# A change to a kernel

A Trainium2 kernel in raw Bass. Each change is traced through the code before it is run; then its result is given, and at the end why.

## The inputs

From the reference program:

~~~python
kernel_name = 'mk_flamingo_gated_d1_seqx_r4_17a505'
~~~

The reference program's inputs, by name, type and shape:

~~~text
x: float32 [8, 112, 256]
ctx_1024: float32 [8, 375, 256]
g_xattn: float32 [1]
g_ffn: float32 [1]
L0_ffn_gate_w: float32 [8, 256]
L0_ffn_gate_b: float32 [8]
L0_ffn_w1: float32 [8, 1024, 256]
L0_ffn_b1: float32 [8, 1024]
L0_ffn_w2: float32 [8, 256, 1024]
L0_ffn_b2: float32 [8, 256]
~~~

## The kernel

This version passes the check below. Parts that the changes do not touch are left out, as marked.

~~~python
from contextlib import ExitStack
import concourse.bass as bass
from concourse import mybir
P = 128
ALU = mybir.AluOpType
ACT = mybir.ActivationFunctionType
AX_X = mybir.AxisListType.X
F32 = mybir.dt.float32
BF16 = mybir.dt.bfloat16
I32 = mybir.dt.int32
U32 = mybir.dt.uint32
EPS = 1e-5
B, S, D = 8, 112, 256
CTX = 375
E, H = 8, 1024
TOKENS = B * S
KD, KH = D // P, H // P
CC, CR = 3, CTX // 3
# ... lines 19 to 25 stand in the diff
SMALL = KD * E + E + E * KH + 2
LEAST = -3.4e38
NOWHERE = 65536.0
def gated_cross_attention_moe(nc, x, ctx_rows, ctx_cols, small, w1t, w2t, b2, out):
    x2_dram = nc.dram_tensor("x2_rows", (TOKENS, ROW), F32, kind="Internal").ap()
    with ExitStack() as stack:
# ... lines 32 to 35 left out
        def sem(name):
            return stack.enter_context(nc.semaphore(name))
        w1 = sb("w1", [P, E, KD * H])
        w2 = sb("w2", [P, E, KH * D])
        b2b = sb("b2b", [P, E * D])
        smalls = sb("smalls", [P, SMALL])
        gw, gb = smalls[:, 0:KD * E], smalls[:, KD * E:(KD + 1) * E]
        b1, gates = smalls[:, (KD + 1) * E:SMALL - 2], smalls[:, SMALL - 2:SMALL]
        tg = sb("tg", [P, 2])
# ... lines 45 to 48 left out
        hidT = region[:, 2 * H:4 * H].rearrange("p (q k n) -> p q k n", q=2, k=KH)
        xg = region[:, 4 * H:4 * H + (E + 2) * ROW].rearrange("p (j n) -> p j n", j=E + 2)
# ... lines 51 to 54 left out
        pick_x = w1[:, E - 1, H:2 * H].rearrange("p (b n) -> p b n", b=B)
        xn = w1[:, E - 2, 0:2 * D].rearrange("p (q n) -> p q n", q=2)
        x2 = sb("x2", [P, B, ROW])
        xnT = sb("xnT", [P, 2, KD * S])
        xn2T = sb("xn2T", [P, 2, KD * S])
        pick_r0 = sb("pick_r0", [P, B, P], BF16)
        pick_e0 = sb("pick_e0", [P, B, 2, E], BF16)
        stats = sb("stats", [P, 6])
# ... lines 63 to 66 left out
        ident = sb("ident", [P, P])
        tri = sb("tri", [P, S], BF16)
        ones = sb("ones", [P, P], BF16)
        iota_r = sb("iota_r", [P, P], BF16)
        iota_e = sb("iota_e", [P, E])
        iota_k = sb("iota_k", [P, SLOTS])
        iota_b = sb("iota_b", [P, B])
        iota_j = sb("iota_j", [P, MAX_OVER])
        row_1 = sb("row_1", [P, 1])
        upto = sb("upto", [P, E, E])
        lg = sb("lg", [P, B, E])
        cand = sb("cand", [P, B, E])
        mx = sb("mx", [P, B])
        first = sb("first", [P, B])
        oh = sb("oh", [P, B, E], BF16)
        rk = sb("rk", [P, B, E])
        rank = sb("rank", [P, B])
        is_e0 = sb("is_e0", [P, B])
# ... lines 85 to 94 left out
        empty0 = sb("empty0", [P, E])
# ... lines 96 to 99 left out
        flags = sb("flags", [P, E, MAX_OVER])
# ... lines 101 to 103 left out
        before = sb("before", [P, MAX_OVER, E])
        before_n = sb("before_n", [P, MAX_OVER, E])
        ej = sb("ej", [P, MAX_OVER])
        sj = sb("sj", [P, MAX_OVER])
        cj = sb("cj", [P, MAX_OVER])
        ctrl = sb("ctrl", [P, 2 * MAX_OVER + 1], I32)
        banks = [ps(f"bank{i}", [P, 512]) for i in range(8)]
        xnT_ps, sc_ps, xg0_ps, at_ps, xn2T_ps, cnt_ps, lg_ps, rk_ps = banks
        tok0_ps, tok_ps = banks[0], banks[1]
# ... lines 113 to 118 stand in the diff
        cx_in = [sem("cx_in0"), sem("cx_in1")]
        w1_in = [sem("w1_in0"), sem("w1_in1")]
        w2_in = [sem("w2_in0"), sem("w2_in1")]
        pool_step = sem("pool_step")
        ident_ok, consts_ok = sem("ident_ok"), sem("consts_ok")
        tg_ok, veps_ok = sem("tg_ok"), sem("veps_ok")
        s1_ok, stats_ok, rstd_ok, xn_ok = sem("s1_ok"), sem("stats_ok"), sem("rstd_ok"), sem("xn_ok")
        xnT_done, xnT_ok = sem("xnT_done"), sem("xnT_ok")
        sc_done, gel_ok = sem("sc_done"), sem("gel_ok")
        at_done, x2_ok = sem("at_done"), sem("x2_ok")
        s2_ok, stats2_ok, rstd2_ok, xn2_ok = sem("s2_ok"), sem("stats2_ok"), sem("rstd2_ok"), sem("xn2_ok")
# ... lines 130 to 139 stand in the diff
        cnt_done, cnt_read = sem("cnt_done"), sem("cnt_read")
        first_in = [sem("first_in0"), sem("first_in1")]
        xg_in = [sem("xg_in0"), sem("xg_in1")]
        over_in = [sem("over_in0"), sem("over_in1")]
        over_idx = sem("over_idx")
        xgn_ok, xgT_done, xgT_ok = sem("xgn_ok"), sem("xgT_done"), sem("xgT_ok")
        h_done = sem("h_done")
        h0_ok, h1_ok = sem("h0_ok"), sem("h1_ok")
        hT_done = sem("hT_done")
        hTa_ok, hTd_ok = sem("hTa_ok"), sem("hTd_ok")
        y_done, base_ok, o_ok = sem("y_done"), sem("base_ok"), sem("o_ok")
        out_done = [sem("out_done0"), sem("out_done1")]
        block = stack.enter_context(nc.Block())
        @block.sync
        def _(sp):
# ... lines 155 to 158 left out
            def load_expert(e, q):
                sp.dma_start(w1[:, e, :], w1t[e]).then_inc(w1_in[q], 16)
                sp.dma_start(w2[:, e, :], w2t[e]).then_inc(w2_in[q], 16)
            def load_x(b, n):
                return sp.dma_start(x2[0:S, b:b + n, 0:D], x[b * S:(b + n) * S].rearrange("(b p) d -> p b d", p=S))
            load_x(0, 1).then_inc(x_in[0], 16)
            load_context(0, 0)
            load_x(2, 2).then_inc(x_in[2], 16)
            load_context(1, 1)
            load_x(4, 4).then_inc(x_in[3], 16)
# ... lines 169 to 193 left out
        def _(pool):
            pool.memset(ident[:], 0.0).then_inc(pool_step, 1)
# ... lines 196 to 221 left out
            def inverse_std(v):
                pool.tensor_tensor(v[:, 3:4], v[:, 1:2], eps[0:S, :], ALU.add).then_inc(veps_ok, 1)
# ... lines 224 to 226 left out
            def of_x(b):
                pool.wait_ge(stats_ok, b + 1)
# ... lines 229 to 231 left out
            for b in range(B):
                pool.wait_ge(stats2_ok, b + 1)
                inverse_std(x2[0:S, b, MEAN:]).then_inc(rstd2_ok, 1)
# ... lines 235 to 246 left out
            for e in (1, 0):
                gather(xg[:, e, :], from_row0[:, e:e + 1]).then_inc(first_in[e], 16)
            for e in range(2, E):
                if e >= 4:
                    pool.wait_ge(xg_in[e % 2], 16 * (e // 2 - 1))
                gather(xg[:, e, :], from_row0[:, e:e + 1]).then_inc(xg_in[e % 2], 16)
            pool.wait_ge(ctrl_ok, 1)
            pool.wait_ge(rows_ok, 1)
            n_over = pool.value_load(ctrl[0:1, 2 * MAX_OVER:2 * MAX_OVER + 1], min_val=0, max_val=MAX_OVER)
            def over_gather(m):
                q = m % 2
                col = pool.value_load(ctrl[0:1, MAX_OVER + m:MAX_OVER + m + 1], min_val=0, max_val=SLOTS - 1)
                pool.tensor_copy(from_over[:, q:q + 1], from_row[:, bass.ds(col, 1)]).then_inc(over_idx, 1)
                pool.tensor_copy(to_over[:, q:q + 1], to_row[:, bass.ds(col, 1)]).then_inc(over_idx, 1)
                pool.wait_ge(over_idx, 2 * (m + 1))
                gather(xg[:, E + q, :], from_over[:, q:q + 1]).then_inc(over_in[q], 16)
            for m in range(2):
                with pool.If(n_over > m):
                    over_gather(m)
            pool.wait_ge(to_rows0_ok, 1)
# ... lines 267 to 285 stand in the diff
                act.wait_ge(xnT_done, b + 1)
                act.activation(xnT[:, b % 2, :], xnT_ps[:, 0:KD * S], ACT.Copy).then_inc(xnT_ok, 1)
            def gelu(b):
                act.wait_ge(sc_done, b + 1)
                if b >= 2:
                    act.wait_ge(at_done, b - 1)
                act.activation(gel[0:CR, b % 2, :], sc_ps[0:CR, 0:CC * S], ACT.Gelu_apprx_tanh).then_inc(gel_ok, 1)
            def xn2T_copy(b):
                act.wait_ge(rstd2_ok, b + 1)
                act.dma_start(x2_dram[b * S:(b + 1) * S, :], x2[0:S, b, :]).then_inc(x2_stored, 16)
                act.wait_ge(xn2T_done, b + 1)
                act.activation(xn2T[:, b % 2, :], xn2T_ps[:, 0:KD * S], ACT.Copy).then_inc(xn2T_ok, 1)
# ... lines 298 to 308 stand in the diff
                if b + 2 < B:
                    xnT_copy(b + 2)
                if b == B - 1:
                    expert_0(0, 3)
                if b >= 1:
# ... lines 314 to 316 left out
            def xgT_copy(j, q, turned=xgT_ps):
                act.wait_ge(xgT_done, j + 1)
                act.activation(xgT[:, q, :], turned[:, 0:D], ACT.Copy).then_inc(xgT_ok, 1)
            def relu(j, q, e, later=True):
                if later:
                    act.wait_ge(y_done, j - 1)
                for k in (0, 2):
                    act.wait_ge(hT_done, 4 * j + k + 1)
                    for r in range(2):
                        act.activation(hidT[:, q, 2 * k + r, :], hT_ps[k][:, r * P:(r + 1) * P], ACT.Relu,
                                       bias=b1[:, bass.ds(e * KH + 2 * k + r, 1)]).then_inc(hTa_ok, 1)
            xgT_copy(0, 0, xg0_ps)
            for j in range(2):
                relu(j, j, j, later=False)
                xgT_copy(j + 1, 1 - j)
            with act.Fori(1, E // 2 - 1) as t:
                for q in range(2):
                    j = 2 * t + q
                    relu(j, q, j)
                    xgT_copy(j + 1, 1 - q)
            relu(E - 2, 0, E - 2)
            xgT_copy(E - 1, 1)
            relu(E - 1, 1, E - 1)
            def h0_copy(m, q):
                act.wait_ge(h_done, 2 * m + 1)
                act.activation(hid[:, q, 0:H // 2], h_ps[0][:], ACT.Copy).then_inc(h0_ok, 1)
            act.wait_ge(ctrl_ok, 1)
            n_over = act.value_load(ctrl[0:1, 2 * MAX_OVER:2 * MAX_OVER + 1], min_val=0, max_val=MAX_OVER)
            with act.If(n_over > 0):
# ... lines 346 to 359 stand in the diff
                dve.wait_ge(x_in[b if b < 2 else 2 + b // 4], 16)
                if b >= 2:
                    dve.wait_ge(xn_ok, b - 1)
                dve.bn_stats(stats[0:S, :], x2[0:S, b, 0:D]).then_inc(s1_ok, 1)
                dve.wait_ge(s1_ok, b + 1)
                dve.bn_aggr(mv[0:S, b % 2, 0:2], stats[0:S, :]).then_inc(stats_ok, 1)
            def norm_x(b):
                if b >= 2:
                    dve.wait_ge(xnT_done, b - 1)
# ... lines 369 to 434 stand in the diff
                residual(b)
# ... lines 436 to 472 stand in the diff
            def step(instruction):
                instruction.then_inc(dve_step, 1)
                steps[0] += 1
                dve.wait_ge(dve_step, steps[0])
            dve.wait_ge(cnt_done, 1)
            for c in range(MAX_OVER):
                last = dve.tensor_scalar(flags[:, :, c], cnt_ps[:, 0:E], float(P * (c + 1)), None, ALU.is_gt)
            last.then_inc(cnt_read, 1)
            dve.wait_ge(cnt_read, 1)
            step(dve.tensor_reduce(over[:], flags[:], AX_X, ALU.add))
            step(dve.tensor_tensor(cum2[:], upto[:], over[:].unsqueeze(1).to_broadcast([P, E, E]), ALU.mult))
            step(dve.tensor_reduce(cum[:], cum2[:], AX_X, ALU.add))
            step(dve.tensor_tensor(before[:], cum[:].unsqueeze(1).to_broadcast([P, MAX_OVER, E]),
                                   iota_j[:].unsqueeze(2).to_broadcast([P, MAX_OVER, E]), ALU.is_le))
# ... lines 487 to 495 left out
            dve.tensor_copy(ctrl[:, 2 * MAX_OVER:2 * MAX_OVER + 1], cum[:, E - 1:E]).then_inc(ctrl_ok, 1)
            def over_picks():
# ... lines 498 to 510 left out
                dve.tensor_scalar(pick_k[0:S, :, 0:SLOTS], pick_k[0:S, :, 0:SLOTS], row_1[0:S, 0:1], None,
                                  ALU.mult).then_inc(picks_ok, 1)
            def over_table():
                dve.wait_ge(tok_done, 1)
                step(dve.tensor_copy(id1[:], tok_ps[:, 0:SLOTS]))
                dve.scalar_tensor_tensor(out=id1[:], in0=tok_ps[:, SLOTS:2 * SLOTS], scalar=float(S), in1=id1[:],
                                         op0=ALU.mult, op1=ALU.add).then_inc(tok_read, 1)
# ... lines 518 to 520 left out
                dve.scalar_tensor_tensor(out=to_row[:], in0=id1[:], scalar=-1.0, in1=empty[:], op0=ALU.add,
                                         op1=ALU.add).then_inc(rows_ok, 1)
            def norm_block(j, q, rows, later=True):
                if later:
                    dve.wait_ge(xgT_done, j - 1)
                dve.tensor_scalar(xgn[:, q, :], rows[:, 0:D], rows[:, MEAN:MEAN + 1], rows[:, RSTD:RSTD + 1],
                                  ALU.subtract, ALU.mult).then_inc(xgn_ok, 1)
            def relu_pair(j, q, e, k):
                dve.wait_ge(hT_done, 4 * j + k + 1)
                for r in range(2):
                    dve.tensor_scalar(hidT[:, q, 2 * k + r, :], hT_ps[k][:, r * P:(r + 1) * P],
                                      b1[:, bass.ds(e * KH + 2 * k + r, 1)], 0.0, ALU.add,
                                      ALU.max).then_inc(hTd_ok, 1)
            def relu(j, q, e):
                dve.wait_ge(y_done, j - 1)
                for k in (1, 3):
                    relu_pair(j, q, e, k)
# ... lines 538 to 547 stand in the diff
            norm_block(1, 1, xg[:, 1, :], later=False)
            relu_pair(0, 0, 0, 3)
            over_picks()
            dve.wait_ge(first_in[0], 16)
            dve.wait_ge(b2_in, 16)
            bias_2(0, xg[:, 0, :])
            finish(0, xg[:, 0, :])
            dve.wait_ge(xg_in[0], 16)
            norm_block(2, 0, xg[:, 2, :], later=False)
# ... lines 557 to 559 left out
            with dve.Fori(0, E // 2 - 2) as t:
# ... lines 561 to 571 left out
            bias_2(E - 3, xg[:, E - 3, :])
            finish(E - 3, xg[:, E - 3, :])
            n_over = dve.value_load(ctrl[0:1, 2 * MAX_OVER:2 * MAX_OVER + 1], min_val=0, max_val=MAX_OVER)
            with dve.If(n_over > 0):
                dve.wait_ge(over_in[0], 16)
                norm_block(E, 0, xg[:, E, :])
            relu(E - 1, 1, E - 1)
            bias_2(E - 2, xg[:, E - 2, :])
            finish(E - 2, xg[:, E - 2, :])
            def h1_copy(m, q):
                dve.wait_ge(h_done, 2 * m + 2)
                dve.tensor_copy(hid[:, q, H // 2:H], h_ps[1][:]).then_inc(h1_ok, 1)
            with dve.If(n_over > 0):
                h1_copy(0, 0)
# ... lines 586 to 608 stand in the diff
            def scores(b):
                pe.wait_ge(xnT_ok, b + 1)
                pe.wait_ge(cxT_in[b % 2], 16 * (b // 2 + 1))
                if b >= 1:
                    pe.wait_ge(gel_ok, b)
                for c in range(CC):
                    for k in range(KD):
                        mm = pe.matmul(sc_ps[0:CR, c * S:(c + 1) * S],
                                       cxT[:, b, k * CTX + c * CR:k * CTX + (c + 1) * CR],
                                       xnT[:, b % 2, k * S:(k + 1) * S], start=(k == 0), stop=(k == KD - 1))
                mm.then_inc(sc_done, 1)
            def attend(b):
# ... lines 621 to 624 left out
                for c in range(CC):
                    mm = pe.matmul(at_ps[0:S, 0:D], gel[0:CR, b % 2, c * S:(c + 1) * S],
                                   cx[0:CR, b, c * D:(c + 1) * D], start=(c == 0), stop=(c == CC - 1))
                mm.then_inc(at_done, 1)
            def turn_xn2(b):
                pe.wait_ge(xn2_ok, b + 1)
                if b >= 1:
                    pe.wait_ge(xn2T_ok, b)
                for k in range(KD):
                    mm = pe.transpose(xn2T_ps[:, k * S:(k + 1) * S], xn2[0:S, b, k * P:(k + 1) * P],
                                      ident[0:S, 0:S])
                mm.then_inc(xn2T_done, 1)
            def logits(b):
                pe.wait_ge(xn2T_ok, b + 1)
                if b >= 3:
                    pe.wait_ge(lg_read, b - 2)
                for k in range(KD):
                    mm = pe.matmul(lg_ps[0:S, b * E:(b + 1) * E], xn2T[:, b % 2, k * S:(k + 1) * S],
                                   gw[:, k * E:(k + 1) * E], start=(k == 0), stop=(k == KD - 1))
                mm.then_inc(lg_done, 1)
            flat = oh[0:S].rearrange("p b e -> p (b e)")
            def same_batch(b, n, **flags):
                return pe.matmul(rk_ps[0:S, b * E:(b + n) * E], tri[0:S, :], flat[:, b * E:(b + n) * E], **flags)
            def batches_before(b, n, shift, **flags):
                to = max(b, shift)
                return pe.matmul(rk_ps[0:S, to * E:(b + n) * E], ones[0:S, 0:S],
                                 flat[:, (to - shift) * E:(b + n - shift) * E], **flags)
            def rank_sums(b, n):
                same_batch(b, n, start=True, stop=False)
                for shift in range(1, b + n):
                    mm = batches_before(b, n, shift, start=False, stop=(shift == b + n - 1))
                mm.then_inc(rk_done, 1)
            def first_block(b):
                for k in range(KD):
                    mm = pe.matmul(xg0_ps[:, k * P:(k + 1) * P], xn2[0:S, b, k * P:(k + 1) * P], pick_x[0:S, b, :],
                                   start=(b == 0 and k == 0), stop=(b == B - 1 and k == KD - 1))
                return mm
            def tokens(b):
                for n in range(2):
# ... lines 664 to 675 stand in the diff
                    scores(b + 1)
                if b + 2 < B:
                    turn_xn(b + 2)
                attend(b)
                if b >= 2:
                    logits(b - 2)
                if 1 <= b < B - 1:
                    turn_xn2(b - 1)
                if b == 5:
                    pe.wait_ge(consts_ok, 8)
                    pe.wait_ge(oh_ok, 1)
                    rank_sums(0, 3)
# ... lines 688 to 709 stand in the diff
                pe.wait_ge(last_pick_x_ok, b - 5)
# ... lines 711 to 717 stand in the diff
            for b in range(B):
                mm = pe.matmul(cnt_ps[:, 0:E], ones[0:S, :], oh[0:S, b, :], start=(b == 0), stop=(b == B - 1))
            mm.then_inc(cnt_done, 1)
            def turn_block(j, q):
                pe.wait_ge(xgn_ok, j)
                for k in range(KD):
                    mm = pe.transpose(xgT_ps[:, k * P:(k + 1) * P], xgn[:, q, k * P:(k + 1) * P], ident[:])
                mm.then_inc(xgT_done, 1)
            def up(e):
                pe.wait_ge(xgT_ok, e + 1)
                pe.wait_ge(w1_in[e % 2], 16 * (e // 2 + 1))
                for part in range(KH):
                    k = part // 2
                    if part % 2 == 0 and e >= 1:
                        pe.wait_ge((hTa_ok, hTd_ok)[k % 2], 4 * (e - 1) + k // 2 * 2 + 2)
                    if part == KH - 2 and e == 0:
                        pe.wait_ge(cnt_read, 1)
                    for n in range(KD):
                        mm = pe.matmul(hT_ps[k][:, part % 2 * P:(part % 2 + 1) * P],
                                       w1[:, e, n * H + part * P:n * H + (part + 1) * P],
# ... lines 738 to 747 stand in the diff
            up(0)
            pe.wait_ge(w2_in[0], 16)
            down(0, 0, 0, range(0, KH - 2))
            turn_block(1, 1)
            down(0, 0, 0, range(KH - 2, KH))
            up(1)
            turn_block(2, 0)
            pe.wait_ge(picks_ok, 1)
            for b in range(B):
                mm = pe.matmul(tok_ps[:, 0:2 * SLOTS], pick_r[0:S, b, :], pick_k[0:S, b, :],
                               start=(b == 0), stop=(b == B - 1))
            mm.then_inc(tok_done, 1)
            for e in range(1, E - 2):
# ... lines 761 to 763 left out
                pe.wait_ge(o_ok, e)
                down(e, e % 2, e)
            def up_over(m, q, e, later=True):
                pe.wait_ge(xgT_ok, E + m + 1)
                for n, read in enumerate((h0_ok, h1_ok)):
                    if later:
                        pe.wait_ge(read, m)
                    for k in range(KD):
                        mm = pe.matmul(h_ps[n][:], xgT[:, q, k * P:(k + 1) * P],
                                       w1[:, e, k * H + n * 512:k * H + (n + 1) * 512],
                                       start=(k == 0), stop=(k == KD - 1))
                    mm.then_inc(h_done, 1)
            def turn_hidden(m, q):
                pe.wait_ge(h0_ok, m + 1)
                pe.wait_ge(h1_ok, m + 1)
                pe.wait_ge(hTa_ok, 4 * (E + m))
                pe.wait_ge(hTd_ok, 4 * (E + m))
                for k in range(KH // 2):
                    for r in range(2):
                        mm = pe.transpose(hT_ps[k][:, r * P:(r + 1) * P],
                                          hid[:, q, (2 * k + r) * P:(2 * k + r + 1) * P], ident[:])
                    mm.then_inc(hT_done, 1)
            pe.wait_ge(ctrl_ok, 1)
            n_over = pe.value_load(ctrl[0:1, 2 * MAX_OVER:2 * MAX_OVER + 1], min_val=0, max_val=MAX_OVER)
            up(E - 1)
            with pe.If(n_over > 0):
                turn_block(E, 0)
            pe.wait_ge(w2_in[0], 16 * E // 2)
            pe.wait_ge(o_ok, E - 2)
            down(E - 2, 0, E - 2)
            with pe.If(n_over > 0):
                pe.wait_ge(tok_read, 1)
                up_over(0, 0, pe.value_load(ctrl[0:1, 0:1], min_val=0, max_val=E - 1), later=False)
            pe.wait_ge(w2_in[1], 16 * E // 2)
            pe.wait_ge(o_ok, E - 1)
            down(E - 1, 1, E - 1, range(0, KH // 2))
# ... lines 800 to 817 stand in the diff
    from concourse.bass_utils import run_bass_kernel_spmd
    arrays = {
        "x": np.ascontiguousarray(x).reshape(TOKENS, D),
        "ctx_rows": np.ascontiguousarray(ctx_1024),
        "ctx_cols": np.ascontiguousarray(
            np.asarray(ctx_1024).transpose(0, 2, 1).reshape(B, KD, P, CTX).transpose(0, 2, 1, 3)).reshape(B, P, KD * CTX),
        "small": np.ascontiguousarray(np.concatenate([
            np.asarray(L0_ffn_gate_w).reshape(E, KD, P).transpose(2, 1, 0).reshape(P, KD * E),
            np.tile(np.asarray(L0_ffn_gate_b), (P, 1)),
            np.asarray(L0_ffn_b1).reshape(E, KH, P).transpose(2, 0, 1).reshape(P, E * KH),
# ... lines 828 to 841 left out
~~~

## The check

Each version is built for the chip and then run in the instruction-level simulator with its race detector on. The run must end, and the outputs must be finite and agree with the reference within bounds. A version can fail by a data race, a semaphore race, a deadlock, NaN or inf, wrong values, a read of memory that it has not written, or a refusal by the build. The simulator fills memory that was never written with NaN and refuses most reads of bytes that still belong to an earlier tile.

## Change 1, to the kernel above

~~~diff
--- before.py
+++ after.py
@@ -19,7 +19,7 @@
 ROW = D + 4
 MEAN, VAR, RSTD, VEPS = D, D + 1, D + 2, D + 3
 CHUNKS = TOKENS // P
-WARM = 19
+WARM = 16
 AHEAD = 4
 MAX_OVER = CHUNKS - 1
 SLOTS = CHUNKS * E
@@ -113,6 +113,7 @@
         h_ps = banks[0:2]
         hT_ps = banks[2:6]
         y_ps, xgT_ps = banks[6], banks[7]
+        y_over_ps = banks[7]
         x_in = [sem("x_in0"), sem("x_in1"), sem("x_in2"), sem("x_in4")]
         small_in, b2_in = sem("small_in"), sem("b2_in")
         cxT_in = [sem("cxT_in0"), sem("cxT_in1")]
@@ -130,10 +131,11 @@
         xn2T_done, xn2T_ok, lg_done = sem("xn2T_done"), sem("xn2T_ok"), sem("lg_done")
         x2_stored = sem("x2_stored")
         dve_step = sem("dve_step")
-        route_step, lg_read, oh_ok = sem("route_step"), sem("lg_read"), sem("oh_ok")
+        lg_read, route_step, cand_ok = sem("lg_read"), sem("route_step"), sem("cand_ok")
+        first_ok, oh_ok, is_e0_ok, empty0_ok = sem("first_ok"), sem("oh_ok"), sem("is_e0_ok"), sem("empty0_ok")
         rk_done, rank_read, rank_ok = sem("rk_done"), sem("rank_read"), sem("rank_ok")
         pick_x_ok, picks0_ok = sem("pick_x_ok"), sem("picks0_ok")
-        last_pick_x_ok, last_picks0_ok = sem("last_pick_x_ok"), sem("last_picks0_ok")
+        last_pick_x_ok, placed = sem("last_pick_x_ok"), sem("placed")
         tok0_done, rows0_ok, to_rows0_ok = sem("tok0_done"), sem("rows0_ok"), sem("to_rows0_ok")
         picks_ok, tok_done, tok_read = sem("picks_ok"), sem("tok_done"), sem("tok_read")
         rows_ok, ctrl_ok = sem("rows_ok"), sem("ctrl_ok")
@@ -267,19 +269,22 @@
             for e in range(E):
                 pool.wait_ge(o_ok, e + 1)
                 scatter(xg[:, e, 0:D], to_row0[:, e:e + 1]).then_inc(out_done[0], 16)
-            for m in range(MAX_OVER):
+            def over_scatter(m):
                 with pool.If(n_over > m):
                     pool.wait_ge(o_ok, E + 1 + m)
                     scatter(xg[:, E + m % 2, 0:D], to_over[:, m % 2:m % 2 + 1]).then_inc(out_done[1], 16)
                     pool.wait_ge(out_done[1], 16 * (m + 1))
-                if m + 2 < MAX_OVER:
-                    with pool.If(n_over > m + 2):
-                        over_gather(m + 2)
+                    if m + 2 < MAX_OVER:
+                        with pool.If(n_over > m + 2):
+                            over_gather(m + 2)
+                    if m + 1 < MAX_OVER:
+                        over_scatter(m + 1)
+            over_scatter(0)
             pool.wait_ge(out_done[0], 16 * E)
         @block.scalar
         def _(act):
+            act.dma_start(x2[0:S, 1, 0:D], x[S:2 * S]).then_inc(x_in[1], 16)
             act.dma_start(smalls[:], small).then_inc(small_in, 16)
-            act.dma_start(x2[0:S, 1, 0:D], x[S:2 * S]).then_inc(x_in[1], 16)
             act.wait_ge(small_in, 16)
             act.activation(tg[:], gates, ACT.Tanh).then_inc(tg_ok, 1)
             def xnT_copy(b):
@@ -298,11 +303,12 @@
             def expert_0(first_b, n):
                 for b in range(first_b, first_b + n):
                     act.wait_ge(picks0_ok, b + 1)
+                    act.wait_ge(is_e0_ok, max(1, b - 1))
                     act.activation(pick_x[0:S, b, :], pick_r0[0:S, b, :], ACT.Copy,
                                    scale=is_e0[0:S, b:b + 1]).then_inc(pick_x_ok, 1)
             xnT_copy(0)
+            xnT_copy(1)
             gelu(0)
-            xnT_copy(1)
             for b in range(B):
                 if b + 1 < B:
                     gelu(b + 1)
@@ -346,14 +352,17 @@
                 xgT_copy(E, 0)
                 h0_copy(0, 0)
                 relu(E, 0, act.value_load(ctrl[0:1, 0:1], min_val=0, max_val=E - 1))
-            with act.Fori(0, MAX_OVER // 2) as t:
-                for q in range(2):
-                    m = 2 * t + q
-                    with act.If(n_over > m + 1):
-                        xgT_copy(E + m + 1, 1 - q)
-                        h0_copy(m + 1, 1 - q)
-                        e = act.value_load(ctrl[0:1, bass.ds(m + 1, 1)], min_val=0, max_val=E - 1)
-                        relu(E + m + 1, 1 - q, e)
+            def next_over(m, q):
+                xgT_copy(E + m + 1, 1 - q)
+                h0_copy(m + 1, 1 - q)
+                e = act.value_load(ctrl[0:1, bass.ds(m + 1, 1)], min_val=0, max_val=E - 1)
+                relu(E + m + 1, 1 - q, e)
+            with act.If(n_over > 1):
+                next_over(0, 0)
+                with act.Fori(0, MAX_OVER // 2) as t:
+                    for r in range(2):
+                        with act.If(n_over > 2 * t + 2 + r):
+                            next_over(2 * t + 1 + r, 1 - r)
         @block.vector
         def _(dve):
             def stats_x(b):
@@ -369,66 +378,97 @@
                 dve.wait_ge(rstd_ok, b + 1)
                 dve.tensor_scalar(xn[0:S, b % 2, :], x2[0:S, b, 0:D], mv[0:S, b % 2, 0:1], mv[0:S, b % 2, 2:3],
                                   ALU.subtract, ALU.mult).then_inc(xn_ok, 1)
-            def residual(b):
+            def add_attention(b):
                 dve.wait_ge(at_done, b + 1)
                 dve.scalar_tensor_tensor(out=x2[0:S, b, 0:D], in0=at_ps[0:S, 0:D], scalar=tg[0:S, 0:1],
                                          in1=x2[0:S, b, 0:D], op0=ALU.mult, op1=ALU.add).then_inc(x2_ok, 1)
+            def stats_x2(b):
                 dve.wait_ge(x2_ok, b + 1)
                 dve.bn_stats(stats2[0:S, :], x2[0:S, b, 0:D]).then_inc(s2_ok, 1)
+            def join_x2(b):
                 dve.wait_ge(s2_ok, b + 1)
                 dve.bn_aggr(x2[0:S, b, MEAN:MEAN + 2], stats2[0:S, :]).then_inc(stats2_ok, 1)
+            def residual(b):
+                add_attention(b)
+                stats_x2(b)
+                join_x2(b)
             def norm_x2(b):
                 dve.wait_ge(rstd2_ok, b + 1)
                 dve.tensor_scalar(xn2[0:S, b, :], x2[0:S, b, 0:D], x2[0:S, b, MEAN:MEAN + 1],
                                   x2[0:S, b, RSTD:RSTD + 1], ALU.subtract, ALU.mult).then_inc(xn2_ok, 1)
-            routed = [0]
-            def link(instruction):
-                instruction.then_inc(route_step, 1)
-                routed[0] += 1
-                dve.wait_ge(route_step, routed[0])
-            def choose(b, n, winners):
-                link(winners)
-                link(dve.tensor_reduce(first[0:S, b:b + n], cand[0:S, b:b + n], AX_X, ALU.max))
+            def largest(b):
+                dve.wait_ge(lg_done, b + 1)
+                dve.tensor_tensor_reduce(out=lg[0:S, b, :], in0=lg_ps[0:S, b * E:(b + 1) * E], in1=gb[0:S, :],
+                                         scale=1.0, scalar=LEAST, op0=ALU.add, op1=ALU.max,
+                                         accum_out=mx[0:S, b:b + 1]).then_inc(lg_read, 1)
+            def candidates(b, group):
+                dve.wait_ge(lg_read, group)
+                dve.scalar_tensor_tensor(out=cand[0:S, b, :], in0=lg[0:S, b, :], scalar=mx[0:S, b:b + 1],
+                                         in1=iota_e[0:S, :], op0=ALU.is_equal, op1=ALU.mult).then_inc(cand_ok, 1)
+            def first_one(b, n, group):
+                dve.wait_ge(cand_ok, group)
+                dve.tensor_reduce(first[0:S, b:b + n], cand[0:S, b:b + n], AX_X, ALU.max).then_inc(first_ok, 1)
+            def one_hot(b, n, group):
+                dve.wait_ge(first_ok, group)
                 dve.tensor_tensor(oh[0:S, b:b + n], iota_e[0:S, :].unsqueeze(1).to_broadcast([S, n, E]),
                                   first[0:S, b:b + n].unsqueeze(2).to_broadcast([S, n, E]),
                                   ALU.is_equal).then_inc(oh_ok, 1)
-                dve.tensor_scalar(is_e0[0:S, b:b + n], first[0:S, b:b + n], float(E), None, ALU.is_equal)
-            reads = [0]
-            def read_logits(instruction):
-                instruction.then_inc(lg_read, 1)
-                reads[0] += 1
-                dve.wait_ge(lg_read, reads[0])
-            def route_group(b, n):
-                dve.wait_ge(lg_done, b + n)
-                read_logits(dve.tensor_tensor(lg[0:S, b:b + n],
-                                              lg_ps[0:S, b * E:(b + n) * E].rearrange("p (b e) -> p b e", b=n),
-                                              gb[0:S, :].unsqueeze(1).to_broadcast([S, n, E]), ALU.add))
-                link(dve.tensor_reduce(mx[0:S, b:b + n], lg[0:S, b:b + n], AX_X, ALU.max))
-                link(dve.tensor_tensor(cand[0:S, b:b + n], lg[0:S, b:b + n],
-                                       mx[0:S, b:b + n].unsqueeze(2).to_broadcast([S, n, E]), ALU.is_equal))
-                choose(b, n, dve.tensor_tensor(cand[0:S, b:b + n], cand[0:S, b:b + n],
-                                               iota_e[0:S, :].unsqueeze(1).to_broadcast([S, n, E]), ALU.mult))
+                dve.tensor_scalar(is_e0[0:S, b:b + n], first[0:S, b:b + n], float(E), None,
+                                  ALU.is_equal).then_inc(is_e0_ok, 1)
+            def route_group():
+                b, n = 0, 3
+                dve.wait_ge(lg_done, n)
+                dve.tensor_tensor(lg[0:S, b:b + n],
+                                  lg_ps[0:S, b * E:(b + n) * E].rearrange("p (b e) -> p b e", b=n),
+                                  gb[0:S, :].unsqueeze(1).to_broadcast([S, n, E]), ALU.add).then_inc(lg_read, 1)
+                dve.wait_ge(lg_read, 1)
+                dve.tensor_reduce(mx[0:S, b:b + n], lg[0:S, b:b + n], AX_X, ALU.max).then_inc(route_step, 1)
+                dve.wait_ge(route_step, 1)
+                dve.tensor_tensor(cand[0:S, b:b + n], lg[0:S, b:b + n],
+                                  mx[0:S, b:b + n].unsqueeze(2).to_broadcast([S, n, E]),
+                                  ALU.is_equal).then_inc(route_step, 1)
+                dve.wait_ge(route_step, 2)
+                dve.tensor_tensor(cand[0:S, b:b + n], cand[0:S, b:b + n],
+                                  iota_e[0:S, :].unsqueeze(1).to_broadcast([S, n, E]), ALU.mult).then_inc(cand_ok, 1)
+                first_one(b, n, 1)
+                one_hot(b, n, 1)
             def route(b):
-                dve.wait_ge(lg_done, b + 1)
-                read_logits(dve.tensor_tensor_reduce(out=lg[0:S, b, :], in0=lg_ps[0:S, b * E:(b + 1) * E],
-                                                     in1=gb[0:S, :], scale=1.0, scalar=LEAST, op0=ALU.add,
-                                                     op1=ALU.max, accum_out=mx[0:S, b:b + 1]))
-                choose(b, 1, dve.scalar_tensor_tensor(out=cand[0:S, b, :], in0=lg[0:S, b, :], scalar=mx[0:S, b:b + 1],
-                                                      in1=iota_e[0:S, :], op0=ALU.is_equal, op1=ALU.mult))
-            def ranks(b, n, group):
+                largest(b)
+                candidates(b, b - 1)
+                first_one(b, 1, b - 1)
+                one_hot(b, 1, b - 1)
+            def own_count(b, n, group):
                 dve.wait_ge(rk_done, group)
                 dve.tensor_tensor(rk[0:S, b:b + n], rk_ps[0:S, b * E:(b + n) * E].rearrange("p (b e) -> p b e", b=n),
                                   oh[0:S, b:b + n], ALU.mult).then_inc(rank_read, 1)
+            def rank_of(b, n, group):
                 dve.wait_ge(rank_read, group)
                 dve.tensor_reduce(rank[0:S, b:b + n], rk[0:S, b:b + n], AX_X, ALU.add).then_inc(rank_ok, 1)
+            def rank_one(b, group):
+                dve.wait_ge(rk_done, group)
+                dve.tensor_tensor_reduce(out=rk[0:S, b, :], in0=rk_ps[0:S, b * E:(b + 1) * E], in1=oh[0:S, b, :],
+                                         scale=1.0, scalar=0.0, op0=ALU.mult, op1=ALU.add,
+                                         accum_out=rank[0:S, b:b + 1]).then_inc(rank_ok, 1)
+            def pick(b, group):
                 dve.wait_ge(rank_ok, group)
-            def picks(first_b, n):
-                for b in range(first_b, first_b + n):
-                    dve.tensor_scalar(pick_r0[0:S, b, :], iota_r[0:S, :], rank[0:S, b:b + 1], None,
-                                      ALU.is_equal).then_inc(picks0_ok, 1)
-            for b in range(AHEAD):
+                dve.tensor_scalar(pick_r0[0:S, b, :], iota_r[0:S, :], rank[0:S, b:b + 1], None,
+                                  ALU.is_equal).then_inc(picks0_ok, 1)
+            def pick_expert_0(b, group):
+                dve.wait_ge(rank_ok, group)
+                dve.wait_ge(is_e0_ok, b - 1)
+                dve.tensor_scalar(pick_x[0:S, b, :], iota_r[0:S, :], rank[0:S, b:b + 1], is_e0[0:S, b:b + 1],
+                                  ALU.is_equal, ALU.mult).then_inc(last_pick_x_ok, 1)
+            def place(b, n):
+                dve.wait_ge(oh_ok, b + n - 2)
+                dve.tensor_scalar(pick_e0[0:S, b:b + n, 0, :], oh[0:S, b:b + n], row_1[0:S, 0:1], None, ALU.mult)
+                dve.scalar_tensor_tensor(out=pick_e0[0:S, b:b + n, 1, :], in0=oh[0:S, b:b + n], scalar=float(S),
+                                         in1=iota_b[0:S, b:b + n].unsqueeze(2).to_broadcast([S, n, E]),
+                                         op0=ALU.mult, op1=ALU.mult).then_inc(placed, 1)
+            stats_x(0)
+            for b in range(1, AHEAD):
                 stats_x(b)
-                norm_x(b)
+                norm_x(b - 1)
+            norm_x(AHEAD - 1)
             dve.wait_ge(tg_ok, 1)
             dve.wait_ge(consts_ok, 8)
             for b in range(B - 1):
@@ -436,37 +476,53 @@
                 if b + AHEAD < B:
                     stats_x(b + AHEAD)
                 if b == 4:
-                    route_group(0, 3)
+                    route_group()
                 if b == 5:
-                    ranks(0, 3, 1)
+                    own_count(0, 3, 1)
+                    rank_of(0, 3, 1)
                 if b >= 5:
                     route(b - 2)
                 if b < B - 2:
                     norm_x2(b)
                 if b == 5:
-                    picks(0, 3)
+                    for c in range(3):
+                        pick(c, 1)
                 if b + AHEAD < B:
                     norm_x(b + AHEAD)
-            residual(B - 1)
-            norm_x2(B - 2)
-            route(B - 3)
-            norm_x2(B - 1)
-            route(B - 2)
-            ranks(3, 3, 2)
-            picks(3, 3)
-            route(B - 1)
-            ranks(6, 2, 3)
-            for b in (6, 7):
-                dve.tensor_scalar(pick_x[0:S, b, :], iota_r[0:S, :], rank[0:S, b:b + 1], is_e0[0:S, b:b + 1],
-                                  ALU.is_equal, ALU.mult).then_inc(last_pick_x_ok, 1)
-            picks(6, 2)
-            dve.tensor_scalar(pick_e0[0:S, :, 0, :], oh[0:S], row_1[0:S, 0:1], None, ALU.mult)
-            dve.scalar_tensor_tensor(out=pick_e0[0:S, :, 1, :], in0=oh[0:S], scalar=float(S),
-                                     in1=iota_b[0:S, :].unsqueeze(2).to_broadcast([S, B, E]),
-                                     op0=ALU.mult, op1=ALU.mult).then_inc(last_picks0_ok, 1)
+            add_attention(7)
+            largest(5)
+            stats_x2(7)
+            candidates(5, 4)
+            join_x2(7)
+            first_one(5, 1, 4)
+            norm_x2(6)
+            one_hot(5, 1, 4)
+            norm_x2(7)
+            own_count(3, 3, 2)
+            largest(6)
+            rank_of(3, 3, 2)
+            candidates(6, 5)
+            pick(3, 2)
+            first_one(6, 1, 5)
+            pick(4, 2)
+            one_hot(6, 1, 5)
+            pick(5, 2)
+            largest(7)
+            rank_one(6, 3)
+            candidates(7, 6)
+            pick_expert_0(6, 3)
+            first_one(7, 1, 6)
+            pick(6, 3)
+            one_hot(7, 1, 6)
+            place(0, 7)
+            rank_one(7, 4)
+            pick_expert_0(7, 4)
+            pick(7, 4)
+            place(7, 1)
             dve.wait_ge(tok0_done, 1)
             dve.tensor_scalar(from_row0[:], tok0_ps[:, 0:E], -1.0, 0.0, ALU.add, ALU.max).then_inc(rows0_ok, 1)
-            link(dve.tensor_scalar(empty0[:], tok0_ps[:, 0:E], 0.0, NOWHERE, ALU.is_equal, ALU.mult))
+            dve.tensor_scalar(empty0[:], tok0_ps[:, 0:E], 0.0, NOWHERE, ALU.is_equal, ALU.mult).then_inc(empty0_ok, 1)
+            dve.wait_ge(empty0_ok, 1)
             dve.scalar_tensor_tensor(out=to_row0[:], in0=tok0_ps[:, 0:E], scalar=-1.0, in1=empty0[:], op0=ALU.add,
                                      op1=ALU.add).then_inc(to_rows0_ok, 1)
             steps = [0]
@@ -538,10 +594,10 @@
             def bias_2(e, rows):
                 dve.scalar_tensor_tensor(out=rows[:, 0:D], in0=b2b[:, bass.ds(e * D, D)], scalar=tg[:, 1:2],
                                          in1=rows[:, 0:D], op0=ALU.mult, op1=ALU.add).then_inc(base_ok, 1)
-            def finish(j, rows):
+            def finish(j, rows, y=y_ps):
                 dve.wait_ge(base_ok, j + 1)
                 dve.wait_ge(y_done, j + 1)
-                dve.scalar_tensor_tensor(out=rows[:, 0:D], in0=y_ps[:, 0:D], scalar=tg[:, 1:2], in1=rows[:, 0:D],
+                dve.scalar_tensor_tensor(out=rows[:, 0:D], in0=y[:, 0:D], scalar=tg[:, 1:2], in1=rows[:, 0:D],
                                          op0=ALU.mult, op1=ALU.add).then_inc(o_ok, 1)
             relu_pair(0, 0, 0, 1)
             dve.wait_ge(first_in[1], 16)
@@ -586,23 +642,34 @@
                 relu(E, 0, dve.value_load(ctrl[0:1, 0:1], min_val=0, max_val=E - 1))
             bias_2(E - 1, xg[:, E - 1, :])
             finish(E - 1, xg[:, E - 1, :])
-            with dve.Fori(0, MAX_OVER // 2) as t:
-                for q in range(2):
-                    m = 2 * t + q
-                    with dve.If(n_over > m):
-                        with dve.If(n_over > m + 1):
-                            dve.wait_ge(over_in[1 - q], 16 * (t + q + 1))
-                            norm_block(E + m + 1, 1 - q, xg[:, E + 1 - q, :])
-                            h1_copy(m + 1, 1 - q)
-                            following = dve.value_load(ctrl[0:1, bass.ds(m + 1, 1)], min_val=0, max_val=E - 1)
-                            relu(E + m + 1, 1 - q, following)
-                        e = dve.value_load(ctrl[0:1, bass.ds(m, 1)], min_val=0, max_val=E - 1)
-                        bias_2(e, xg[:, E + q, :])
-                        finish(E + m, xg[:, E + q, :])
+            def next_over(m, q, landed):
+                dve.wait_ge(over_in[1 - q], 16 * landed)
+                norm_block(E + m + 1, 1 - q, xg[:, E + 1 - q, :])
+                h1_copy(m + 1, 1 - q)
+                e = dve.value_load(ctrl[0:1, bass.ds(m + 1, 1)], min_val=0, max_val=E - 1)
+                relu(E + m + 1, 1 - q, e)
+            def end_over(m, q):
+                e = dve.value_load(ctrl[0:1, bass.ds(m, 1)], min_val=0, max_val=E - 1)
+                bias_2(e, xg[:, E + q, :])
+                finish(E + m, xg[:, E + q, :], y_over_ps)
+            with dve.If(n_over > 0):
+                with dve.If(n_over > 1):
+                    next_over(0, 0, 1)
+                end_over(0, 0)
+            with dve.If(n_over > 1):
+                with dve.Fori(0, MAX_OVER // 2) as t:
+                    for r in range(2):
+                        m, q = 2 * t + 1 + r, 1 - r
+                        with dve.If(n_over > m):
+                            with dve.If(n_over > m + 1):
+                                next_over(m, q, t + 2)
+                            end_over(m, q)
         @block.tensor
         def _(pe):
             def turn_xn(b):
                 pe.wait_ge(xn_ok, b + 1)
+                if b >= 1:
+                    pe.wait_ge(xnT_ok, b)
                 for k in range(KD):
                     mm = pe.transpose(xnT_ps[:, k * S:(k + 1) * S], xn[0:S, b % 2, k * P:(k + 1) * P], ident[0:S, 0:S])
                 mm.then_inc(xnT_done, 1)
@@ -664,12 +731,14 @@
                     mm = pe.matmul(tok0_ps[:, 0:E], pick_r0[0:S, b, :], pick_e0[0:S, b, n, :],
                                    start=(b == 0 and n == 0), stop=(b == B - 1 and n == 1))
                 return mm
+            def keep_warm(n):
+                for _ in range(n):
+                    pe.transpose(cnt_ps[:, 0:P], ident[:], ident[:])
             pe.wait_ge(ident_ok, 1)
-            for _ in range(WARM):
-                pe.transpose(cnt_ps[:, 0:P], ident[:], ident[:])
+            keep_warm(WARM)
             turn_xn(0)
+            turn_xn(1)
             scores(0)
-            turn_xn(1)
             pe.wait_ge(small_in, 16)
             for b in range(B):
                 if b + 1 < B:
@@ -688,22 +757,28 @@
             for b in range(3):
                 pe.wait_ge(pick_x_ok, b + 1)
                 first_block(b)
-            turn_xn2(B - 2)
-            logits(B - 2)
+            turn_xn2(6)
             pe.wait_ge(oh_ok, 4)
             pe.wait_ge(rank_read, 1)
             rank_sums(3, 3)
-            turn_xn2(B - 1)
-            logits(B - 1)
+            keep_warm(3)
+            logits(6)
+            turn_xn2(7)
+            keep_warm(6)
+            logits(7)
+            keep_warm(1)
+            pe.wait_ge(oh_ok, 5)
             pe.wait_ge(rank_read, 2)
-            for shift in (6, 5, 4, 3, 2, 7):
-                batches_before(6, 2, shift, start=(shift == 6), stop=False)
-            for b in range(3, 5):
-                pe.wait_ge(pick_x_ok, b + 1)
-                first_block(b)
+            rank_sums(6, 1)
+            pe.wait_ge(pick_x_ok, 4)
+            first_block(3)
+            pe.wait_ge(rank_ok, 3)
+            for shift in range(1, 8):
+                batches_before(7, 1, shift, start=(shift == 1), stop=False)
+            pe.wait_ge(pick_x_ok, 5)
+            first_block(4)
             pe.wait_ge(oh_ok, 6)
-            same_batch(6, 2, start=False, stop=False)
-            batches_before(6, 2, 1, start=False, stop=True).then_inc(rk_done, 1)
+            same_batch(7, 1, start=False, stop=True).then_inc(rk_done, 1)
             pe.wait_ge(pick_x_ok, 6)
             first_block(5)
             for b in (6, 7):
@@ -711,7 +786,7 @@
                 mm = first_block(b)
             mm.then_inc(xgT_done, 1)
             pe.wait_ge(picks0_ok, B)
-            pe.wait_ge(last_picks0_ok, 1)
+            pe.wait_ge(placed, 2)
             for b in range(B):
                 mm = tokens(b)
             mm.then_inc(tok0_done, 1)
@@ -738,10 +813,10 @@
                                        xgT[:, e % 2, n * P:(n + 1) * P], start=(n == 0), stop=(n == KD - 1))
                     if part % 2 == 1:
                         mm.then_inc(hT_done, 1)
-            def down(j, q, e, parts=range(KH)):
+            def down(j, q, e, parts=range(KH), y=y_ps):
                 for part in parts:
                     pe.wait_ge((hTa_ok, hTd_ok)[part // 2 % 2], 4 * j + part // 4 * 2 + part % 2 + 1)
-                    mm = pe.matmul(y_ps[:, 0:D], hidT[:, q, part, :], w2[:, e, part * D:(part + 1) * D],
+                    mm = pe.matmul(y[:, 0:D], hidT[:, q, part, :], w2[:, e, part * D:(part + 1) * D],
                                    start=(part == 0), stop=(part == KH - 1))
                 if part == KH - 1:
                     mm.then_inc(y_done, 1)
@@ -800,18 +875,27 @@
             with pe.If(n_over > 0):
                 turn_hidden(0, 0)
             down(E - 1, 1, E - 1, range(KH // 2, KH))
-            with pe.Fori(0, MAX_OVER // 2) as t:
-                for q in range(2):
-                    m = 2 * t + q
-                    with pe.If(n_over > m):
-                        with pe.If(n_over > m + 1):
-                            turn_block(E + m + 1, 1 - q)
-                            up_over(m + 1, 1 - q,
-                                    pe.value_load(ctrl[0:1, bass.ds(m + 1, 1)], min_val=0, max_val=E - 1))
-                            turn_hidden(m + 1, 1 - q)
-                        e = pe.value_load(ctrl[0:1, bass.ds(m, 1)], min_val=0, max_val=E - 1)
-                        pe.wait_ge(o_ok, E + m)
-                        down(E + m, q, e)
+            def next_over(m, q):
+                turn_block(E + m + 1, 1 - q)
+                e = pe.value_load(ctrl[0:1, bass.ds(m + 1, 1)], min_val=0, max_val=E - 1)
+                up_over(m + 1, 1 - q, e)
+                turn_hidden(m + 1, 1 - q)
+            def end_over(m, q):
+                e = pe.value_load(ctrl[0:1, bass.ds(m, 1)], min_val=0, max_val=E - 1)
+                down(E + m, q, e, y=y_over_ps)
+            with pe.If(n_over > 0):
+                with pe.If(n_over > 1):
+                    next_over(0, 0)
+                end_over(0, 0)
+            with pe.If(n_over > 1):
+                with pe.Fori(0, MAX_OVER // 2) as t:
+                    for r in range(2):
+                        m, q = 2 * t + 1 + r, 1 - r
+                        with pe.If(n_over > m):
+                            with pe.If(n_over > m + 1):
+                                pe.wait_ge(o_ok, E + m)
+                                next_over(m, q)
+                            end_over(m, q)
 def kernel(x, ctx_1024, g_xattn, g_ffn, L0_ffn_gate_w, L0_ffn_gate_b, L0_ffn_w1, L0_ffn_b1, L0_ffn_w2, L0_ffn_b2):
     import numpy as np
     import concourse.bacc as bacc
~~~

### Trace

1. Hunks in order.
 - WARM goes 19 to 16. `y_over_ps = banks[7]` is a new name on the bank of `xgT_ps`.
 - New semaphores: `cand_ok`, `first_ok`, `is_e0_ok`, `empty0_ok`, `placed`.
 - Pool: the overflow scatters become nested Ifs.
 - ACT: DMA order, an `is_e0_ok` wait, `xnT_copy(1)` ahead of `gelu(0)`, overflow block 1 peeled.
 - DVE: routing split into small functions and interleaved by hand; `rank_one`, `place`; `finish` takes a bank; overflow peeled.
 - PE: `turn_xn` waits `xnT_ok`; `keep_warm` on bank 5; ranks of batches 6 and 7 split on bank 7; overflow `down` moves to bank 7, with o_ok waits moved.

2. Start. PE runs turn_xn(0), turn_xn(1), scores(0). Can turn_xn(1) overwrite bank 0 under the ACT read? It waits `xnT_ok, 1`, the end of xnT_copy(0). ACT then runs copy(1), which needs xnT_done 2, and PE provides that before scores(0). xnT_copy(2) overwrites xnT[0] only after gelu(0) has seen sc_done 1. No cycle and no overwrite.

3. DVE start: stats_x(0), stats_x(1), norm_x(0), stats_x(2), norm_x(1), stats_x(3), norm_x(2), norm_x(3). stats_x(2) waits xn_ok 1, and norm_x(0) is already issued; stats_x(3) waits 2, from norm_x(1). norm_x(3) waits xnT_done 2, which turn_xn(1) gives. bn_stats(1) rewrites `stats` after bn_aggr(0) reads it with no wait between. The Trainium skill describes DVE as strict FIFO, with the pipe emptied before the next op starts; its stale-data warning is about read-after-write, whereas here the earlier op is the reader. Closed.

4. Logit counts. route_group gives lg_read, cand_ok, first_ok, oh_ok and is_e0_ok 1 each; batch b of 3 to 7 brings each to b-1. The calls candidates(5,4), (6,5), (7,6) and the matching first_one and one_hot calls agree. logits(6) waits lg_read 4, which is largest(5); logits(7) waits 5, which is largest(6). So bank 6 is never written under a DVE read. largest(7) waits lg_done 8, and PE issues logits(7) before any wait on a later DVE result.

5. Tail deadlock test. DVE add_attention(7) needs at_done 8 and largest(5) needs lg_done 6, both from the PE loop. PE turn_xn2(6) needs norm_x2(6), and nothing DVE needs from turn_xn2(6) comes before norm_x2(6). rank_sums(3,3) needs oh_ok 4, from one_hot(5), and rank_read 1. own_count(3,3,2) waits rk_done 2; largest(6) needs logits(6), next on PE. turn_xn2(7) needs norm_x2(7), already issued on DVE. ACT's tail around xn2T_copy(7) is left out; pick(3) to pick(5) depend on no logits(7), so neither order of that copy and expert_0(3, 3) makes a cycle here.

6. Ranks 6 and 7. rank_sums(6,1) runs same_batch and shifts 1 to 6, hence batches 0 to 5, with stop at shift 6; it waits oh_ok 5 and rank_read 2. rk_done is 3. rank_one(6,3) reads bank 7 and increments rank_ok to 3. Can batch 7's sums hit bank 7 during that read? `pe.wait_ge(rank_ok, 3)` comes first. Shifts 1 to 7 then cover batches 6 to 0, start at shift 1; same_batch after oh_ok 6 accumulates and gives rk_done 4. Clearing the bank's bits is harmless since the older columns are read. The interleaved first_block calls write bank 2, with one start.

7. rank_one reads one PSUM input, `rk_ps`, and one SBUF input, `oh`. It takes the same instruction form as largest. RAW on oh[7] is covered by rk_done 4, since PE waited oh_ok 6. pick waits rank_ok 1, 2, 3, 4; pick_expert_0 waits is_e0_ok 5 and 6. Eight picks give picks0_ok 8. ACT waits is_e0_ok 1,1,1,2,3,4 for batches 0 to 5, which match.

8. place(0,7) waits oh_ok 5, which includes batch 6; place(7,1) waits 6. placed reaches 2 and PE waits 2 before tokens. Both tensor ops of each place are on DVE, and the second one's increment follows the first in FIFO completion. All of pick_e0 is written. keep_warm writes only bank 5, before the cnt matmuls start that bank afresh. empty0_ok replaces link in place.

9. Pool nesting. over_scatter(m+1) inside If(n_over > m) tests n_over > m+1, so the executed set is the same. out_done[1] is still waited before each re-gather. ACT runs next_over(2t+1+r) when n_over > 2t+2+r: m = 1, 2, 3 and so on. DVE landed: block 2 in buffer 0 needs over_in[0] 32, t=0 gives 16*2; block 3 in buffer 1 also 32; block 4 at t=1 gives 48. Right.

10. Overflow bank 7, n_over = 1. turn_block(E) writes bank 7, ACT copies it, and up_over waits xgT_ok E+1. down(E) then writes `y_over_ps` with start while DVE may read bank 6 for E-1: different banks. finish(E) waits y_done E+1 and reads bank 7. Nothing writes bank 7 afterwards. Closed without an o_ok wait.

11. n_over = 2. PE: next_over(0), whose xgT_ok wait closes the ACT read, then down(E) into bank 7. Trip t=0, r=0: m=1; `n_over > m + 1` is false, so `pe.wait_ge(o_ok, E + m)` is skipped and end_over(1) runs down(E+1) into bank 7. Does any wait order it behind finish(E)? down waits hTa_ok and hTd_ok up to 4(E+1)+4. DVE produced its share in next_over(0), before end_over(0). ACT's relu does not involve finish. So nothing orders PE's start matmul behind DVE's read of y for block E: a race and a bank conflict.

12. n_over = 3 or more: m=1 waits o_ok E+1, which protects both turn_block and down. The last block, m = n_over-1, is again unguarded. So the hole exists exactly when n_over >= 2; the old code waited before every overflow `down`.

13. Does the drawn input reach it? n_over sums, over experts, the blocks beyond the first 128 tokens. 896 tokens over 8 experts average 112, so 0, 1 or 2 extra blocks are all plausible; the printed lines do not fix the count. The new structure peels block 0 and skips all loops unless n_over > 1, which fits a drawn input with one overflow block, though it does not prove it.

14. Weighing. The main path closes: counts, banks and order agree. The one fault found is the unguarded last overflow `down` into bank 7, which needs two overflow blocks. With one, the riskiest new access is rank_one(6) beside batch 7's sums on bank 7, closed by `pe.wait_ge(rank_ok, 3)`. The forecast is a narrow pass, with a data race as the alternative should n_over be 2 or more.

Verdict before the run: it passes the check (chance of passing: 57 in 100).

### Result

The version failed with a data race.

~~~text
RaceCondition: Single-core race (core 0)
WRITE(stats) without proper synchronization with prior op READ(stats) which is DVE instruction #2, but this WRITE is only synchronized with DVE instructions through #1.
Prior Instruction I-1038 : DVE BNStatsAggregate wait:S[s1_ok]>=1 out=[dt.float32@mv_set:[[8, 112], [1, 2]]] in=[dt.float32@stats_set:[[6, 112], [1, 6]]]  update:S[stats_ok]++1
Current Instruction I-1040 : DVE BNStats wait:S[x_in1]>=16 out=[dt.float32@stats_set:[[6, 112], [1, 6]]] in=[dt.float32@x2_set+260:[[2080, 112], [1, 256]]]  update:S[s1_ok]++1
~~~

## Trying a fix

The message names the WRITE of `stats` by I-1040, `bn_stats(1)`. It is ordered only behind DVE instruction #1, while I-1038, `bn_aggr(0)`, is #2 and still counts as reading `stats`. Before change 1, `norm_x(b)` and its `rstd_ok` wait stood between; the new start issues `stats_x(1)` directly after `stats_x(0)`. `stats_x(2)` and `stats_x(3)` follow `norm_x(0)` and `norm_x(1)` and wait for their `xn_ok`, which covers `bn_aggr(1)` and `bn_aggr(2)`. Queue order, on which step 3 rested, is not accepted. A repair can wait for `stats_ok` to reach b before `bn_stats(b)`; inside `stats_x` it serves every caller. The same unguarded overwrite stands in step 11: the last overflow `down` starts in bank 7 without waiting for `finish`. Hoisting its `o_ok` wait covers it.

~~~diff
--- before.py
+++ after.py
@@ -370,4 +370,6 @@
                 if b >= 2:
                     dve.wait_ge(xn_ok, b - 1)
+                if b >= 1:
+                    dve.wait_ge(stats_ok, b)
                 dve.bn_stats(stats[0:S, :], x2[0:S, b, 0:D]).then_inc(s1_ok, 1)
                 dve.wait_ge(s1_ok, b + 1)
@@ -893,6 +895,6 @@
                         m, q = 2 * t + 1 + r, 1 - r
                         with pe.If(n_over > m):
+                            pe.wait_ge(o_ok, E + m)
                             with pe.If(n_over > m + 1):
-                                pe.wait_ge(o_ok, E + m)
                                 next_over(m, q)
                             end_over(m, q)
~~~

`bn_aggr(b - 1)` brings `stats_ok` to b and is already issued, so the new wait ends and orders the write behind the read. The hoisted wait needs `finish(E + m - 1)`, which needs no later PE work. Neither wait adds an increment. `stats2` is covered by `rstd2_ok` or by the waits of `route(4)`. The remaining risk is a second fault in the interleaved tail or in left-out lines; the counts recounted there agree. Chance of passing: 83 in 100.

The patched version passed the check.

The run confirms the `stats_ok` wait, which cures the reported race; the version was not run on a chip. From `stats_x(4)` on the wait repeats what `rstd_ok` covers; it could stand only at the opening calls. The hoisted `o_ok` wait came in the same run, untested alone, and nothing shows that the input reaches it.

## Why change 1 failed

The message points to the rule: on DVE, a write needs a wait or an explicit drain that covers the earlier compute reader. Before the change, `rstd_ok` gave it through Pool, which waits `stats_ok, b + 1` first; the line that increments `rstd_ok` is among those left out.

Chip harm is unclear. The Trainium skill's VectorE page measures stale same-engine read-after-write, whereas this pair is a write-after-read, and it adds that an instruction that is not held starts before the pipe empties.

The trace in hindsight. Step 3 found the exact pair, "bn_stats(1) rewrites `stats` after bn_aggr(0) reads it with no wait between", and then closed it on FIFO order and the pipe drain. It assumed that issue order satisfies the race detector, and it left out the page's qualification that an instruction which is not held starts earlier. The kernel itself hinted at the need: in the same function `dve.wait_ge(xn_ok, b - 1)` keeps the `bn_aggr` write of `mv` behind the read of `mv` in `norm_x(b - 2)`, a write-after-read on one engine.

Step 14's "The main path closes" falls with it.

Steps 11 and 12 name a second fault, which the printed code supports: with n_over >= 2, the last overflow `down` into bank 7 has no `o_ok` wait behind the preceding `finish`. The patched version adds that wait. Whether the check's input reaches that path no run shown settles, so step 13's doubt stays open.

To carry over. When a change hoists one DVE call over another, list the waits inside the call passed over. For each buffer that a DVE call rewrites, find a wait or an explicit drain that covers its last reader, even a compute reader on DVE itself, because this checker does not accept issue order for it.
